# Expert MLP tile loop: new PSUM bank layout for the up and down projections, with matching waits on the tensor engine

A Trainium2 kernel in raw Bass, reviewed for correctness before it was run.

## The reference

~~~python
import numpy as np
import jax
import jax.numpy as jnp
def _softmax(x, axis=-1):
    return jax.nn.softmax(x, axis=axis)
def _gelu(x):
    return jax.nn.gelu(x, approximate=True)
def _silu(x):
    return jax.nn.silu(x)
def _sigmoid(x):
    return jax.nn.sigmoid(x)
def _layernorm(x, axis=-1, eps=1e-05):
    m = jnp.mean(x, axis=axis, keepdims=True)
    v = jnp.var(x, axis=axis, keepdims=True)
    return (x - m) / jnp.sqrt(v + eps)
def _scatter_add(tgt, idx, src, axis=0):
    return tgt.at[idx].add(src)
def _segment_sum(src, seg, n):
    return jax.ops.segment_sum(src, seg, n)
kernel_name = 'mk_gps_d1_gnn_r32_85af66'
def setup_inputs(seed: int=0):
    np.random.seed(seed)
    _w = jnp.asarray
    def _rec_inputs():
        import jax
        import jax.numpy as jnp
        _gk = jax.random.key(seed)
        x = -0.0002117 + 1 * jax.random.normal(jax.random.fold_in(_gk, 1), (3125, 256), jnp.float32)
        src = jax.random.randint(jax.random.fold_in(_gk, 2), (50000,), 0, 3125, jnp.int32)
        dst = jax.random.randint(jax.random.fold_in(_gk, 3), (50000,), 0, 3125, jnp.int32)
        _o = jnp.argsort(dst, stable=True)
        src = src[_o]
        dst = dst[_o]
        return (x, src, dst)
    x, src, dst = _rec_inputs()
    def _L0_gnn_setup():
        import jax, jax.numpy as jnp
        import numpy as np
        N_NODES = 3125
        N_EDGES = 50000
        NUM_CLASSES = 256
        HIDDEN = 128
        def _gcn_norm(edge_index, num_nodes):
            src, dst = (edge_index[0], edge_index[1])
            loop = jnp.arange(num_nodes, dtype=src.dtype)
            src = jnp.concatenate([src, loop])
            dst = jnp.concatenate([dst, loop])
            deg = jax.ops.segment_sum(jnp.ones_like(dst, dtype=jnp.float32), dst, num_segments=num_nodes)
            deg_inv_sqrt = jnp.where(deg > 0, jax.lax.rsqrt(deg), 0.0)
            norm = deg_inv_sqrt[src] * deg_inv_sqrt[dst]
            return (src, dst, norm)
        def _gcn_conv(x, W, b, src, dst, norm, num_nodes):
            h = x @ W
            msgs = h[src] * norm[:, None]
            out = jax.ops.segment_sum(msgs, dst, num_segments=num_nodes)
            return out + b
        key = jax.random.key(seed)
        k1, k2, k3, k4 = jax.random.split(key, 4)
        x = jax.random.normal(k1, (N_NODES, NUM_CLASSES), dtype=jnp.float32)
        edge_index = jax.random.randint(k2, (2, N_EDGES), 0, N_NODES, dtype=jnp.int32)
        W1 = jax.random.normal(k3, (NUM_CLASSES, HIDDEN), dtype=jnp.float32) / np.sqrt(NUM_CLASSES)
        b1 = jnp.zeros((HIDDEN,), dtype=jnp.float32)
        W2 = jax.random.normal(k4, (HIDDEN, NUM_CLASSES), dtype=jnp.float32) / np.sqrt(HIDDEN)
        b2 = jnp.zeros((NUM_CLASSES,), dtype=jnp.float32)
        return {'x': x, 'edge_index': edge_index, 'W1': W1, 'b1': b1, 'W2': W2, 'b2': b2}
    _L0_gnn_all = _L0_gnn_setup()
    _L0_gnn_in = {k: v for k, v in _L0_gnn_all.items() if k in ('W1', 'b1', 'W2', 'b2')}
    del _L0_gnn_all
    def _L0_mix_setup():
        import jax, jax.numpy as jnp
        import numpy as np
        DIM = 256
        HEADS = 4
        DIM_HEAD = 32
        NUM_MEM = 4
        HIDDEN = HEADS * DIM_HEAD
        SCALE = DIM_HEAD ** (-0.5)
        def rmsnorm(x, g):
            n = jnp.linalg.norm(x, axis=-1, keepdims=True)
            return x / jnp.maximum(n, 1e-12) * g * x.shape[-1] ** 0.5
        key = jax.random.key(seed)
        ks = jax.random.split(key, 8)
        B, N = (4, 512)
        return {'x': jax.random.normal(ks[0], (B, N, DIM), jnp.float32), 't': jax.random.normal(ks[1], (B,), jnp.float32), 'w_qkv': jax.random.normal(ks[2], (DIM, 3 * HIDDEN), jnp.float32) * 0.02, 'mem_kv': jax.random.normal(ks[3], (2, HEADS, DIM_HEAD, NUM_MEM), jnp.float32), 'w_out': jax.random.normal(ks[4], (HIDDEN, DIM), jnp.float32) * 0.02, 'b_out': jnp.zeros((DIM,), jnp.float32), 'g_out': jnp.ones((DIM,), jnp.float32), 'g_pre': jnp.ones((DIM,), jnp.float32)}
    _L0_mix_all = _L0_mix_setup()
    _L0_mix_in = {k: v for k, v in _L0_mix_all.items() if k in ('t', 'w_qkv', 'mem_kv', 'w_out', 'b_out', 'g_out', 'g_pre')}
    del _L0_mix_all
    def _L0_ffn_setup():
        import jax, jax.numpy as jnp
        import numpy as np
        NUM_EXPERTS = 8
        TOP_K = 2
        B, S, D = (8, 256, 256)
        def _moe(tokens, router_w, w1, b1, w2, b2):
            N = tokens.shape[0]
            E = router_w.shape[0]
            logits = tokens.astype(jnp.float32) @ router_w.astype(jnp.float32).T
            probs = jax.nn.softmax(logits, axis=-1)
            rw, re = jax.lax.top_k(probs, TOP_K)
            if TOP_K > 1:
                rw = rw / jnp.maximum(rw.sum(-1, keepdims=True), 1e-12)
            rw = rw.astype(tokens.dtype)
            combine = jnp.zeros((N, E), tokens.dtype).at[jnp.arange(N)[:, None], re].set(rw)
            out = tokens
            for e in range(E):
                h = jax.nn.gelu(tokens @ w1[e] + b1[e], approximate=False)
                y = h @ w2[e] + b2[e]
                out = out + combine[:, e:e + 1] * y
            return out
        key = jax.random.key(seed)
        ks = jax.random.split(key, 4)
        scale = 1.0 / np.sqrt(D).astype(np.float32)
        return {'input_embeddings': jax.random.normal(ks[0], (B, S, D), jnp.float32), 'router_w': jax.random.normal(ks[1], (NUM_EXPERTS, D), jnp.float32) * scale, 'w1': jax.random.normal(ks[2], (NUM_EXPERTS, D, D), jnp.float32) * scale, 'b1': jnp.zeros((NUM_EXPERTS, D), jnp.float32), 'w2': jax.random.normal(ks[3], (NUM_EXPERTS, D, D), jnp.float32) * scale, 'b2': jnp.zeros((NUM_EXPERTS, D), jnp.float32)}
    _L0_ffn_all = _L0_ffn_setup()
    _L0_ffn_in = {k: v for k, v in _L0_ffn_all.items() if k in ('router_w', 'w1', 'b1', 'w2', 'b2')}
    del _L0_ffn_all
    return {'x': x, 'src': src, 'dst': dst, 'L0_gnn_W1': _L0_gnn_in['W1'], 'L0_gnn_b1': _L0_gnn_in['b1'], 'L0_gnn_W2': _L0_gnn_in['W2'], 'L0_gnn_b2': _L0_gnn_in['b2'], 'L0_mix_t': _L0_mix_in['t'], 'L0_mix_w_qkv': _L0_mix_in['w_qkv'], 'L0_mix_mem_kv': _L0_mix_in['mem_kv'], 'L0_mix_w_out': _L0_mix_in['w_out'], 'L0_mix_b_out': _L0_mix_in['b_out'], 'L0_mix_g_out': _L0_mix_in['g_out'], 'L0_mix_g_pre': _L0_mix_in['g_pre'], 'L0_ffn_router_w': _L0_ffn_in['router_w'], 'L0_ffn_w1': _L0_ffn_in['w1'], 'L0_ffn_b1': _L0_ffn_in['b1'], 'L0_ffn_w2': _L0_ffn_in['w2'], 'L0_ffn_b2': _L0_ffn_in['b2']}
def reference(x, src, dst, L0_gnn_W1, L0_gnn_b1, L0_gnn_W2, L0_gnn_b2, L0_mix_t, L0_mix_w_qkv, L0_mix_mem_kv, L0_mix_w_out, L0_mix_b_out, L0_mix_g_out, L0_mix_g_pre, L0_ffn_router_w, L0_ffn_w1, L0_ffn_b1, L0_ffn_w2, L0_ffn_b2):
    import jax
    import jax.numpy as jnp
    def _L0_gnn_ref(x, edge_index, W1, b1, W2, b2):
        import jax, jax.numpy as jnp
        import numpy as np
        N_NODES = 3125
        N_EDGES = 50000
        NUM_CLASSES = 256
        HIDDEN = 128
        def _gcn_norm(edge_index, num_nodes):
            src, dst = (edge_index[0], edge_index[1])
            loop = jnp.arange(num_nodes, dtype=src.dtype)
            src = jnp.concatenate([src, loop])
            dst = jnp.concatenate([dst, loop])
            deg = jax.ops.segment_sum(jnp.ones_like(dst, dtype=jnp.float32), dst, num_segments=num_nodes)
            deg_inv_sqrt = jnp.where(deg > 0, jax.lax.rsqrt(deg), 0.0)
            norm = deg_inv_sqrt[src] * deg_inv_sqrt[dst]
            return (src, dst, norm)
        def _gcn_conv(x, W, b, src, dst, norm, num_nodes):
            h = x @ W
            msgs = h[src] * norm[:, None]
            out = jax.ops.segment_sum(msgs, dst, num_segments=num_nodes)
            return out + b
        n = x.shape[0]
        src, dst, norm = _gcn_norm(edge_index, n)
        h = jax.nn.relu(_gcn_conv(x, W1, b1, src, dst, norm, n))
        out = _gcn_conv(h, W2, b2, src, dst, norm, n)
        return out
    def _L0_mix_ref(x, t, w_qkv, mem_kv, w_out, b_out, g_out, g_pre):
        import jax, jax.numpy as jnp
        import numpy as np
        DIM = 256
        HEADS = 4
        DIM_HEAD = 32
        NUM_MEM = 4
        HIDDEN = HEADS * DIM_HEAD
        SCALE = DIM_HEAD ** (-0.5)
        def rmsnorm(x, g):
            n = jnp.linalg.norm(x, axis=-1, keepdims=True)
            return x / jnp.maximum(n, 1e-12) * g * x.shape[-1] ** 0.5
        b, n, c = x.shape
        xn = rmsnorm(x, g_pre)
        qkv = xn @ w_qkv
        q, k, v = jnp.split(qkv, 3, axis=-1)
        def to_heads(z):
            return z.reshape(b, n, HEADS, DIM_HEAD).transpose(0, 2, 3, 1)
        q, k, v = map(to_heads, (q, k, v))
        mk = jnp.broadcast_to(mem_kv[0], (b, HEADS, DIM_HEAD, NUM_MEM))
        mv = jnp.broadcast_to(mem_kv[1], (b, HEADS, DIM_HEAD, NUM_MEM))
        k = jnp.concatenate([mk, k], axis=-1)
        v = jnp.concatenate([mv, v], axis=-1)
        q = jax.nn.softmax(q, axis=-2) * SCALE
        k = jax.nn.softmax(k, axis=-1)
        context = jnp.einsum('bhdn,bhen->bhde', k, v)
        out = jnp.einsum('bhde,bhdn->bhen', context, q)
        out = out.transpose(0, 3, 1, 2).reshape(b, n, HIDDEN)
        out = rmsnorm(out @ w_out + b_out, g_out)
        return out + x
    def _L0_ffn_ref(input_embeddings, router_w, w1, b1, w2, b2):
        import jax, jax.numpy as jnp
        import numpy as np
        NUM_EXPERTS = 8
        TOP_K = 2
        B, S, D = (8, 256, 256)
        def _moe(tokens, router_w, w1, b1, w2, b2):
            N = tokens.shape[0]
            E = router_w.shape[0]
            logits = tokens.astype(jnp.float32) @ router_w.astype(jnp.float32).T
            probs = jax.nn.softmax(logits, axis=-1)
            rw, re = jax.lax.top_k(probs, TOP_K)
            if TOP_K > 1:
                rw = rw / jnp.maximum(rw.sum(-1, keepdims=True), 1e-12)
            rw = rw.astype(tokens.dtype)
            combine = jnp.zeros((N, E), tokens.dtype).at[jnp.arange(N)[:, None], re].set(rw)
            out = tokens
            for e in range(E):
                h = jax.nn.gelu(tokens @ w1[e] + b1[e], approximate=False)
                y = h @ w2[e] + b2[e]
                out = out + combine[:, e:e + 1] * y
            return out
        b, s, d = input_embeddings.shape
        tokens = input_embeddings.reshape(b * s, d)
        return _moe(tokens, router_w, w1, b1, w2, b2).reshape(b, s, d)
    edge_index = jnp.stack([src, dst])
    xn = _layernorm(x, axis=-1)
    x = x + _L0_gnn_ref(xn, edge_index, L0_gnn_W1, L0_gnn_b1, L0_gnn_W2, L0_gnn_b2) + _L0_mix_ref(xn[None], L0_mix_t, L0_mix_w_qkv, L0_mix_mem_kv, L0_mix_w_out, L0_mix_b_out, L0_mix_g_out, L0_mix_g_pre)[0]
    x = x + _L0_ffn_ref(_layernorm(x, axis=-1)[None], L0_ffn_router_w, L0_ffn_w1, L0_ffn_b1, L0_ffn_w2, L0_ffn_b2)[0]
    return x
_drawn_inputs = setup_inputs
def setup_inputs(seed=0):
    import zlib
    import numpy as np
    out = dict(_drawn_inputs(seed))
    spreads = {'L0_gnn_b1': (0.0, 0.297),
     'L0_gnn_b2': (0.0, 0.1),
     'L0_mix_b_out': (0.0, 0.1),
     'L0_mix_g_out': (1.0, 0.2),
     'L0_mix_g_pre': (1.0, 0.6),
     'L0_ffn_b1': (0.0, 0.522),
     'L0_ffn_b2': (0.0, 0.353)}
    factors = {'L0_mix_w_qkv': 8.0, 'L0_mix_mem_kv': 8.0, 'L0_mix_w_out': 8.0}
    for name, (base, spread) in spreads.items():
        noise = np.random.default_rng([zlib.crc32(name.encode()), seed]).standard_normal(out[name].shape)
        drawn = base * np.exp(spread * noise) if base else spread * noise
        out[name] = jnp.asarray(drawn.astype(out[name].dtype))
    for name, factor in factors.items():
        out[name] = (out[name] * factor).astype(out[name].dtype)
    return out
~~~

## The kernel before

This version failed with a data race:

~~~text
PsumBankConflict: PSUM bank conflict (core 0): Activation READ(psB) and the earlier PE WRITE(psB) both use PSUM bank 2, partitions 0-31, and nothing orders them: the earlier instruction is PE instruction #4142 and engine Activation is only synchronized with PE instructions through #4136. Two engines may not access one 2048-byte PSUM bank within the same 32-partition quadrant at the same time, reads included and whether or not their bytes overlap (here partitions 0-127 on PE and 0-127 on Activation): the bank is one single-ported RAM per partition and the hardware does not arbitrate. On trn2 the NEFF runs to completion and NRT reports TRAINIUM_NC_ERROR_TYPE_PSUM_COLLISION (NRT_EXEC_COMPLETED_WITH_ERR, code 1004), a colliding read can return corrupted data and a colliding Activation or DVE write is mostly dropped; measured for every pairing of a PE write, an Activation read or write and a DVE read or write in one block, clean across quadrants and across banks. Order the two with a semaphore wait, or put them on different banks. (neuron-cc's scheduler fences such pairs, in a pass concourse does not run; Tile serializes the accesses to each PSUM bank.)
Prior Instruction I-8880 :  PE Matmult out=[dt.float32@psB_set+256:[[1024, 128], [1, 256]]] in=[dt.float32r@xT_hi_set+256:[[1024, 128], [1, 256]], dt.float32r@w1_now_set+896:[[2048, 128], [1, 128]]] start_tensor_calc=False stop_tensor_calc=True tile_size=(128, 128) tile_position=(0, 0)  update:S[upped]++1
[cut]
~~~

Parts that the change does not touch are left out, as marked.

~~~python
from contextlib import ExitStack
import concourse.bass as bass
from concourse import mybir
ALU = mybir.AluOpType
ACT = mybir.ActivationFunctionType
AX = mybir.AxisListType
F32 = mybir.dt.float32
BF16 = mybir.dt.bfloat16
F16 = mybir.dt.float16
F32R = mybir.dt.float32r
I32 = mybir.dt.int32
P = 128
NODES, DIM, HID, EDGES = 3125, 256, 128, 50000
HEADS, HEAD_DIM, MEM = 4, 32, 4
EXPERTS = 8
W = 5
PT = 125
C = 5
SLOTS = C * W
WINDOWS = NODES // W
EDGE_TILES = -(-EDGES // P)
TCH = -(-EDGE_TILES // P)
TLAST = EDGE_TILES - (TCH - 1) * P
STEPS = 1024
CH = STEPS // P
KEYS = SLOTS * W
NO_NODE = 4000
NO_KEY = 1000.0
UNIT = 8
GROUP = 4
UNITS = P // UNIT
PAIR = 2
BUFFERS = 3
SPILLED = CH - BUFFERS
SECOND_ORDER = [*range(SPILLED, CH), *range(SPILLED)]
SUM_GROUPS = ((0, 1), (2, 3), (4,))
SG = len(SUM_GROUPS)
QKV = 3 * HID
ROW = DIM + EXPERTS + 1
SLOT = 256
REGION = -(-NODES // SLOT) * SLOT
MOE_TILES = (2 * NODES + EXPERTS * (SLOT - 1)) // SLOT
X_BUFS = 4
SKIP = 4095
assert SKIP >= NODES
assert EDGE_TILES + WINDOWS - 1 <= STEPS and SLOTS * PT == NODES
TILE_GROUPS = [(n, min(4, SLOTS - n)) for n in range(0, SLOTS, 4)]
# ... lines 48 to 60 left out
def gps_layer(nc, x, src, dst, gnn_w1, gnn_b1, gnn_w2, gnn_b2, w_qkv, mem_kv, w_out, b_out, g_out,
              g_pre, router_w, moe_w1, moe_b1, moe_w2, moe_b2, out):
    ctx = ExitStack()
    with ctx:
        def sb(name, shape, dt, scope=ctx):
            return scope.enter_context(nc.sbuf_tensor(name, shape, dt))
        def sem(name):
            return ctx.enter_context(nc.semaphore(name))
        psA, psB, psC, psD = (ctx.enter_context(nc.psum_tensor(f"ps{n}", [P, 1024], F32)) for n in "ABCD")
# ... lines 70 to 96 left out
        SUMS_BYTES = (2 * CH * W * HID * 2 + W * HID * 4 + W * P * 4)
        COUNTS_BYTES = KEYS * P * 2
        HOT_BYTES = 2 * UNIT * 2 * P * 2
        HS2_BYTES = SLOTS * 2 * HID * 2
        COUNTS_AT = SUMS_BYTES + HS2_BYTES + HOT_BYTES + 2 * 2 * HID * 4
# ... lines 102 to 186 left out
        slots = nc.dram_tensor("expert_slots", [EXPERTS * REGION + SLOT, ROW], F32).ap()
        kept = nc.dram_tensor("kept_counts", [SPILLED, P, P * KEYS], F16).ap()
# ... lines 189 to 353 left out
        TOKEN_PARTS = ((0, 0, W, psA[:, 0:W * P]), (1, 0, 3, psA[:, W * P:8 * P]), (1, 3, W, psC[:, DIM:2 * DIM]))
        LOGITS, RANKS, TOTAL = psC[0:PT, 512:512 + W * EXPERTS], psC[0:PT, 576:576 + W * EXPERTS], psC[0:1, 640:640 + EXPERTS]
        NODE_ORDER = (4, 0, 1, 2, 3)
# ... lines 357 to 369 left out
        def _(sp):
# ... lines 371 to 437 left out
            for t in range(-2, MOE_TILES):
                if t + 2 < MOE_TILES:
                    n = t + 2
                    at = sp.value_load(tab_r[0:1, n:n + 1], min_val=0, max_val=EXPERTS * REGION)
                    if n >= X_BUFS:
                        sp.wait_ge(slots_transposed, n - X_BUFS + 1)
                        sp.wait_ge(gate_ok, n - X_BUFS + 1)
                        sp.wait_ge(gate_row_ok, n - X_BUFS + 1)
                    sp.dma_start(xs[:, n % X_BUFS], slots[bass.ds(at, SLOT), :].rearrange("(p q) f -> p q f", q=2)).then_inc(slots_in[n % X_BUFS], 16)
                if t >= 0:
                    e = sp.value_load(tab_e[0:1, t:t + 1], min_val=0, max_val=EXPERTS - 1)
# ... lines 449 to 454 left out
        IN_W = 16 * 17
        IN_EDGES = 16 * 10
        @block.gpsimd
        def _(pool):
# ... lines 459 to 477 left out
            for c in range(C):
                pool.wait_ge(weights_in_row, c + 1)
                pool.wait_ge(place_ok, c + 1)
                for d in range(W):
                    for j in range(2):
                        n = W * c + d
                        pool.indirect_dma_start(slots[:, :], bass.IndirectOffsetOnAxis(place[0:PT, j, n:n + 1], 0), rows[0:PT, c % 2, d, :],
                                                None).then_inc(spread, 16)
            pool.wait_ge(stored, 32 * C)
            for t in range(MOE_TILES):
# ... lines 488 to 494 left out
        CONSTS = 9
        FIRST = 9
        assert FIRST + P // UNIT == SLOTS
        @block.vector
        def _(v):
# ... lines 500 to 504 left out
            st.did(v.tensor_scalar(prev_w[:], prev_dst[:], 1.0 / W, -0.4, ALU.mult, ALU.add))
            v.tensor_scalar(ident[:], ident_row[:], ident_col[:], None, ALU.is_equal).then_inc(ident_ok, 1)
            st.did(v.tensor_scalar(diag[:], ident_row[:], ident_col[:], 1.0 / P, ALU.is_equal, ALU.mult))
            st.wait()
# ... lines 509 to 531 left out
            v.wait_ge(q_spread, 2)
            v.scalar_tensor_tensor(r_in[:], outside[:], NO_KEY, psB[:], ALU.mult, ALU.add).then_inc(q_used, 1)
            v.wait_ge(q_spread, 3)
            v.scalar_tensor_tensor(key, outside[:].rearrange("p (g s) -> p g s", s=PAIR), NO_KEY,
                                   psC[:].rearrange("p (g s) -> p g s", s=PAIR), ALU.mult, ALU.add).then_inc(q_used, 1)
            v.wait_ge(q_spread, 4)
            v.tensor_copy(brow, psD[:].rearrange("p (g s) -> p g s", s=PAIR)).then_inc(q_used, 1)
            st.wait()
            for n in range(SLOTS):
                st.did(v.bn_aggr(mv[0:PT, n, :], stats[0:PT, n, :]))
            st.wait()
            v.tensor_scalar(small[0:PT, 2, :], mv[0:PT, :, 1], 1e-5, None, ALU.add).then_inc(var_ok, 1)
            v.wait_ge(std_ok, 1)
            st.did(v.reciprocal(rstd[0:PT, :], small[0:PT, 3, :]))
# ... lines 546 to 562 left out
            for d in range(W):
                v.tensor_scalar(r_hot[:, d, :], r_in[:], float(d), None, ALU.is_equal).then_inc(window_node_hot_ok, 1)
            v.wait_ge(q_spread, 5)
            st.did(v.tensor_tensor(w_of_s[:], s_of[:], psA[:, 0:CH], ALU.subtract))
            st.wait()
            for k in range(CH):
                v.tensor_scalar(sel[:, k, :], iota_s[:, 0:WINDOWS], w_of_s[:, k:k + 1], None, ALU.is_equal).then_inc(sel_ok, 1)
            v.wait_ge(step_degree_in, 1)
            v.tensor_copy(cnt[:], psA[:, 64:64 + CH * W]).then_inc(step_degree_ok, 1)
            v.wait_ge(degree_in, 1)
            v.tensor_scalar(small[0:PT, 0, :], psA[0:PT, 128:128 + SLOTS], 1.0, None, ALU.add).then_inc(degree_ok, 1)
            v.wait_ge(degree_root_ok, 1)
            v.reciprocal(dinv[0:PT, :], small[0:PT, 1, :]).then_inc(dinv_ok, 1)
# ... lines 576 to 651 left out
            def make_scale(layer):
# ... lines 653 to 655 left out
                v.wait_ge(max_in, layer + 1)
                st.did(v.tensor_reduce(top_hs[:, 0:1], psD[0:1, 768:768 + PT], AX.X, ALU.max))
                st.wait()
                st.did(v.tensor_scalar(top_hs[:, 0:1], top_hs[:, 0:1], 2.0 ** -90, None, ALU.max))
                st.wait()
                bits = top_hs[:, :].bitcast(I32)
                st.did(v.tensor_scalar(bits[:, 1:2], bits[:, 0:1], 0xFF << 23, None, ALU.bitwise_and))
                st.wait()
                st.did(v.tensor_scalar(bits[:, 2:3], bits[:, 1:2], -1.0, float((2 * 127 + 14) << 23), ALU.mult, ALU.add))
                st.did(v.tensor_scalar(bits[:, 3:4], bits[:, 1:2], float((14 - 7) << 23), None, ALU.subtract))
                st.wait()
                v.nop().then_inc(pow_ok, 1)
                v.wait_ge(pow_in, layer + 1)
                st.did(v.tensor_copy(scale[:, :], psD[:, 896:898]))
                st.wait()
                v.nop().then_inc(scale_ok, 1)
# ... lines 672 to 680 left out
            v.nop().then_inc(attention_dve, 1)
            v.tensor_copy(memvT[:, 0:P], psB[0:MEM, 256:256 + P]).then_inc(attention_dve, 1)
            st.did(v.tensor_copy(memkT[:], psB[0:MEM, 0:P]))
            st.wait()
            v.tensor_tensor(memkT[:], memkT[:], psA[0:MEM, 256:256 + HID], ALU.subtract).then_inc(attention_dve, 1)
# ... lines 686 to 692 left out
            v.wait_ge(attention_pe, 3)
            st.did(v.tensor_copy(ctx_sb[:], psB[:, 512:512 + P + 1]))
            st.wait()
            st.did(v.reciprocal(zinv[:], ctx_sb[:, P:P + 1]))
# ... lines 697 to 701 left out
            v.wait_ge(attention_pe, 4)
            v.tensor_copy(ctxT[:], psB[:, 0:P]).then_inc(attention_dve, 1)
            v.wait_ge(router_in, 1)
            v.tensor_copy(wr[:], psD[:, 0:2 * EXPERTS].rearrange("p (k e) -> p k e", k=2)).then_inc(router_ok, 1)
            v.tensor_copy(eb1[:], psD[:, 128:128 + 2 * EXPERTS]).then_inc(router_ok, 1)
            st.did(v.tensor_copy(eb2[:], eb2_raw[:]))
            st.wait()
            st.did(v.tensor_tensor(eb2[32:64, :], eb2_raw[32:64, :], eb2[32:64, :].bitcast(F32), ALU.subtract))
            v.wait_ge(attention_pe, 5)
            v.tensor_copy(wmix[:], psB[:, 256:256 + DIM]).then_inc(attention_dve, 1)
            for g, (n0, tiles) in enumerate(TILE_GROUPS):
                v.wait_ge(attended, g + 1)
                v.tensor_tensor(mix[0:PT, n0:n0 + tiles, :], (psC, psB)[g % 2][0:PT, 0:DIM * tiles].rearrange("p (t f) -> p t f", f=DIM),
                                bout_all[0:PT, :].unsqueeze(1).to_broadcast([PT, tiles, DIM]), ALU.add).then_inc(attended_ok, 1)
            v.wait_ge(attended_norm_ok, 1)
# ... lines 717 to 734 left out
            for layer in range(2):
# ... lines 736 to 766 left out
                if layer == 0:
                    for c in range(C):
                        v.wait_ge(hs_ok, c + (C + 1))
                        dv = dinv[0:PT, W * c:W * c + W].unsqueeze(2).to_broadcast([PT, W, HID])
                        v.wait_ge(merged, c + 1)
                        v.scalar_tensor_tensor(post_v, (psD, psA)[c % 2][0:PT, 0:W * HID].rearrange("p (d f) -> p d f", d=W), scale[0:PT, 1:2],
                                               hs[0:PT, W * c:W * c + W, :], ALU.mult, ALU.add).then_inc(merge_used, 1)
                        v.wait_ge(merge_used, c + 2)
# ... lines 775 to 783 left out
                    make_scale(1)
                    st.did(v.tensor_scalar(second_scale[0:PT, :], dinv[0:PT, :], scale[0:PT, 1:2], None, ALU.mult))
                    with v.Fori(0, C) as c:
                        hs_low(c, c + C)
            v.wait_ge(consts, CONSTS + 1)
            st.did(v.tensor_scalar(before[:], ident_row[:], ident_col[:], None, ALU.is_gt))
            st.did(v.tensor_scalar(all_ones[:], ident_row[:], 0.0, 1.0, ALU.mult, ALU.add))
            st.did(v.tensor_scalar(region_at[:], ident_row[:, 0:EXPERTS], float(REGION), None, ALU.mult))
            st.did(v.tensor_scalar(b2_ones[:], ident_row[0:64], 0.0, 1.0, ALU.mult, ALU.add))
            st.did(v.memset(passed[:], 0.0))
# ... lines 794 to 796 left out
            def router(c):
# ... lines 798 to 812 left out
                v.wait_ge(prob_exp, c + 1)
                st.did(v.tensor_scalar(gap[0:PT], odds[0:PT], 1.0, None, ALU.add))
                st.wait()
                st.did(v.reciprocal(share[0:PT, 0], gap[0:PT]))
# ... lines 817 to 835 left out
            for c in range(C):
# ... lines 837 to 850 left out
                st.wait()
                v.tensor_scalar(small[0:PT, 2, 0:W], mv[0:PT, 0:W, 1], 1e-5, None, ALU.add).then_inc(var_ok, 1)
                if c >= 2:
                    slot_places(c - 2)
# ... lines 855 to 877 left out
            v.wait_ge(total_in, 1)
            st.did(v.tensor_scalar(tiles_f[:], TOTAL, 1.0 / SLOT, 0.498, ALU.mult, ALU.add))
            st.wait()
            st.did(v.tensor_copy(tiles_i[:], tiles_f[:]))
# ... lines 882 to 888 left out
            st.did(v.tensor_tensor(past_e[:], tiles_end[:, :].unsqueeze(1).to_broadcast([1, MOE_TILES, EXPERTS]),
                                   ident_row[0:1, 0:MOE_TILES].unsqueeze(2).to_broadcast([1, MOE_TILES, EXPERTS]), ALU.is_le))
            st.wait()
            st.did(v.tensor_reduce(tile_e[:], past_e[:], AX.X, ALU.add))
            st.did(v.tensor_tensor(past_n[:], past_e[:], tiles_n[:, :].unsqueeze(1).to_broadcast([1, MOE_TILES, EXPERTS]), ALU.mult))
            st.wait()
            v.tensor_scalar(tab_e[:], tile_e[:], EXPERTS - 1.0, None, ALU.min).then_inc(table_ok, 1)
            st.did(v.tensor_reduce(tile_n[:], past_n[:], AX.X, ALU.add))
            st.wait()
            st.did(v.tensor_tensor(tile_n[:], ident_row[0:1, 0:MOE_TILES], tile_n[:], ALU.subtract))
            st.did(v.tensor_scalar(tile_at_r[:], tile_e[:], float(REGION), None, ALU.mult))
            st.wait()
            st.did(v.scalar_tensor_tensor(tile_at_r[:], tile_n[:], float(SLOT), tile_at_r[:], ALU.mult, ALU.add))
            st.wait()
            v.tensor_scalar(tab_r[:], tile_at_r[:], float(EXPERTS * REGION), None, ALU.min).then_inc(table_ok, 1)
            v.wait_ge(table_ok, 2)
            for t in range(-2, MOE_TILES):
                if t + 2 < MOE_TILES:
                    n = t + 2
                    e = v.value_load(tab_e[0:1, n:n + 1], min_val=0, max_val=EXPERTS - 1)
                    v.wait_ge(slots_high_ok, n + 1)
                    if n >= 2:
                        v.wait_ge(upped, 2 * n - 2)
                    v.tensor_tensor(xT_lo[:, n % 2], psA[:, 512 * (n % 2):512 * (n % 2) + 512].rearrange("p (k s) -> p k s", k=2),
                                    xT_hi[:, n % 2].bitcast(F32), ALU.subtract).then_inc(slots_low_ok, 1)
                    if n >= 2:
                        v.wait_ge(y_ok, 2 * n - 2)
                    if n >= 3:
                        v.wait_ge(added, 16 * 2 * (n - 2))
                    v.wait_ge(slots_in[n % X_BUFS], 16 * (n // X_BUFS + 1))
                    v.tensor_scalar(to_row[:, n % 3, :], xs[:, n % X_BUFS, :, DIM + EXPERTS], float(SKIP), None, ALU.add).then_inc(gate_row_ok, 1)
                    v.tensor_copy(gate[:, n % 2, :], xs[:, n % X_BUFS, :, bass.ds(DIM + e, 1)].rearrange("p q a -> p (q a)")).then_inc(gate_ok, 1)
                if 0 <= t + 1 < MOE_TILES:
                    n = t + 1
                    v.wait_ge(hidden_high_ok, n + 1)
                    v.tensor_tensor(h_lo[:, n % 2], g_sb[:, n % 2], h_hi[:, n % 2].bitcast(F32), ALU.subtract).then_inc(hidden_low_ok, 1)
                if t >= 0:
                    v.wait_ge(gate_ok, t + 1)
                    if t >= 3:
                        v.wait_ge(added, 16 * 2 * (t - 2))
                    for q in range(2):
                        v.wait_ge(down, 2 * t + q + 1)
                        v.tensor_scalar(y[:, t % 3, q, :], psC[:, 512 * (t % 2) + DIM * q:512 * (t % 2) + DIM * q + DIM], gate[:, t % 2, q:q + 1], None,
                                        ALU.mult).then_inc(y_ok, 1)
        @block.tensor
        def _(pe):
            pe.wait_ge(q_ready, 1)
            for q, ps in ((q_wt, psA), (q_r, psB), (q_key, psC), (q_b, psD)):
                for half in range(2):
                    for c in range(TCH):
                        k = P if c < TCH - 1 else TLAST
                        m = pe.matmul(ps[:, 512 * half:512 * half + 512], q[0:k, c, :], tile_at[0:k, c, 512 * half:512 * half + 512],
                                      start=(c == 0), stop=(c == TCH - 1))
                m.then_inc(q_spread, 1)
            pe.wait_ge(q_used, 1)
            for k in range(CH):
                for c in range(TCH):
                    n = P if c < TCH - 1 else TLAST
                    m = pe.matmul(psA[:, k:k + 1], tile_at[0:n, c, P * k:P * k + P], t_of16[0:n, c:c + 1], start=(c == 0), stop=(c == TCH - 1))
            m.then_inc(q_spread, 1)
            def degrees():
                pe.wait_ge(window_node_hot_ok, W)
                pe.wait_ge(sel_ok, CH)
                for k in range(CH):
                    for d in range(W):
                        m = pe.matmul(psA[:, 64 + W * k + d:65 + W * k + d], r_hot[:, d, P * k:P * k + P], ones16[:, 0:1], start=True, stop=True)
                m.then_inc(step_degree_in, 1)
                pe.wait_ge(step_degree_ok, 1)
                for c in range(C):
                    for k in range(CH):
                        m = pe.matmul(psA[0:PT, 128 + W * c:128 + W * c + W], sel[:, k, PT * c:PT * c + PT], cnt[:, W * k:W * k + W],
                                      start=(k == 0), stop=(k == CH - 1))
                m.then_inc(degree_in, 1)
            pe.wait_ge(ident_ok, 1)
            pe.wait_ge(q_used, 4)
            def transposes(n):
                pe.wait_ge(xn_ok, n + 1)
                if n >= 2:
                    pe.wait_ge(xn_transposed_ok, n - 1)
                for k in range(2):
                    m = pe.transpose(psB[:, 512 * (n % 2) + P * k:512 * (n % 2) + P * k + PT], xn[0:PT, n, P * k:P * k + P], ident[0:PT, 0:PT])
                m.then_inc(xn_transposed, 1)
            def project(n):
                if n == 0:
                    pe.wait_ge(wcat_ok, 2)
# ... lines 974 to 977 left out
                for k in range(2):
                    m = pe.matmul(psC[0:PT, 512 * (n % 2):512 * (n % 2) + 512], xnT[:, n % 2, k, :], wcat[:, k, :], start=(k == 0), stop=(k == 1))
                m.then_inc(projected, 1)
            def build(g, j, slot, ps):
# ... lines 982 to 992 left out
            for n in range(SLOTS):
# ... lines 994 to 998 left out
                if n >= FIRST:
                    for j in range(2):
                        g = 2 * (n - FIRST) + j
                        build(g, j, (n - FIRST) % 2, (psA, psD)[(n - FIRST) % 2])
            def spread_scale(layer):
                pe.wait_ge(max_ok, layer + 1)
                pe.transpose(psD[0:1, 768:768 + PT], hs_max[0:PT, 0:1], ident[0:PT, 0:PT]).then_inc(max_in, 1)
                pe.wait_ge(pow_ok, layer + 1)
                pe.matmul(psD[:, 896:898], ones_row[:, :], top_hs[:, 2:4], start=True, stop=True).then_inc(pow_in, 1)
            pe.wait_ge(attention_dve, 1)
            pe.wait_ge(counts_ok, UNITS)
            pe.transpose(psA[:, 0:PT], kmax[0:PT, :], ident[0:PT, 0:PT]).then_inc(attention_pe, 1)
            pe.wait_ge(attention_dve, 3)
            pe.wait_ge(projected_qkv_ok, SLOTS)
            pe.transpose(psB[0:MEM, 0:P], mem_k[:], ident[:, :])
            pe.transpose(psB[0:MEM, 256:256 + P], mem_v[:], ident[:, :])
            pe.matmul(psA[:, 256:256 + P], kmax_mat[:], ident[:, :], start=True, stop=True).then_inc(attention_pe, 1)
            spread_scale(0)
            pe.wait_ge(attention_dve, 9)
            for n in range(SLOTS):
                if n % W == 0:
                    pe.wait_ge(k_exp, n // W + 1)
                pe.matmul(psB[:, 512:512 + P + 1], qkv[0:PT, n, HID:2 * HID], qkv[0:PT, n, 2 * HID:3 * HID + 1], start=(n == 0), stop=False)
            pe.wait_ge(k_exp, C + 1)
            pe.matmul(psB[:, 512:512 + P + 1], memkT[:], memvT[:], start=False, stop=True).then_inc(attention_pe, 1)
            pe.wait_ge(attention_dve, 13)
            pe.transpose(psB[:, 0:P], ctx_m[:], ident[:, :]).then_inc(attention_pe, 1)
            pe.wait_ge(attention_dve, 14)
            pe.matmul(psB[:, 256:256 + DIM], ctxT[:], wout[:], start=True, stop=True).then_inc(attention_pe, 1)
            pe.wait_ge(q_done, C)
            def q_transposes(g):
# ... lines 1030 to 1032 left out
                for t in range(tiles):
                    m = pe.transpose(psD[:, 512 * (g % 2) + PT * t:512 * (g % 2) + PT * t + PT], qkv[0:PT, n0 + t, 0:HID], ident[0:PT, 0:PT])
                m.then_inc(q_transposed, 1)
            for k in range(2):
                pe.transpose(psD[:, EXPERTS * k:EXPERTS * k + EXPERTS], rw_nat[:, P * k:P * k + P], ident[0:EXPERTS, 0:EXPERTS])
            pe.transpose(psD[:, 128:128 + 2 * EXPERTS], eb1_nat[:], ident[0:2 * EXPERTS, 0:2 * EXPERTS]).then_inc(router_in, 1)
            pe.wait_ge(attention_pe, 5)
            pe.wait_ge(attention_dve, 15)
            pe.wait_ge(router_ok, 2)
            q_transposes(0)
            for g, (n0, tiles) in enumerate(TILE_GROUPS):
# ... lines 1044 to 1048 left out
                for t in range(tiles):
                    m = pe.matmul((psC, psB)[g % 2][0:PT, DIM * t:DIM * t + DIM], qT[:, g % 2, PT * t:PT * t + PT], wmix[:], start=True, stop=True)
                m.then_inc(attended, 1)
            SUM_LIST = [(g, a, d) for g, ds in enumerate(SUM_GROUPS) for a in range(SLOTS) for d in ds]
            def add_sum(buf, i, nth):
# ... lines 1054 to 1061 left out
                if a == SLOTS - 1 and last:
                    m.then_inc(summed, 1)
            def merge(c, used, ps=psD):
                pe.wait_ge(merge_used, used)
                for lo, hi in ((0, 512), (512, W * HID)):
# ... lines 1067 to 1074 left out
            for layer in range(2):
                if layer == 0:
                    for k in range(CH):
                        pe.wait_ge(counts_ok, UNITS * (k + 1))
                        due = 0
                        for j in range(2 * UNITS if k < CH - 1 else 0):
                            g = 2 * UNITS * (k + 1) + j
                            build(g, j, j // 2 % 2, (psA, psD)[j // 2 % 2])
                            while 2 * UNITS * due < (len(SUM_LIST) - 6) * (j + 1):
                                add_sum(k % BUFFERS, due, k)
# ... lines 1085 to 1089 left out
                    for c in range(C):
                        merge(c, max(c, 1), (psD, psA)[c % 2])
                else:
                    spread_scale(layer)
# ... lines 1094 to 1099 left out
            def merge_transposed(c):
                if c:
                    pe.wait_ge(second_sums_ok, 2 * c)
                for d in range(W):
                    o = psD[:, PT * d:PT * d + PT] if d < 4 else psD[:, 512:512 + PT]
                    for part in range(2):
                        pe.matmul(o, hs2[0:PT, W * c + d, part, :], diag[0:PT, 0:PT], start=part == 0, stop=False)
# ... lines 1107 to 1122 left out
            def token_transposes(c):
# ... lines 1124 to 1126 left out
                for j in range(2 * W):
                    if j == 8:
                        pe.wait_ge(second_ok, W * min(c + 1, C - 1) + 1)
                    o = psA[:, P * j:P * j + PT] if j < 8 else psC[:, DIM + P * (j - 8):DIM + P * (j - 8) + PT]
                    m = pe.transpose(o, rows[0:PT, c % 2, j % W, P * (j // W):P * (j // W) + P], ident[0:PT, 0:PT])
                m.then_inc(tok_transposed, 1)
            THREE = ((0, 0), (0, 1), (1, 0))
# ... lines 1134 to 1149 left out
                    m = pe.matmul(RANKS[:, EXPERTS * (d + 1):].rearrange("p (n e) -> p n e", e=EXPERTS), all_ones[0:PT, 0:PT],
                                  member[0:PT, d:d + 1, :].to_broadcast([PT, W - 1 - d, EXPERTS]), start=False, stop=d == W - 2, skip_group_check=True)
                m.then_inc(rank_in, 1)
            merge_transposed(0)
            for c in range(C):
                times_w2(c)
                if c >= 2:
                    ranks(c - 2)
                if c >= 1:
                    token_transposes(c - 1)
                if c < C - 1:
                    merge_transposed(c + 1)
                if c >= 1:
                    logits(c - 1)
            token_transposes(C - 1)
            ranks(C - 2)
            logits(C - 1)
            ranks(C - 1)
            pe.wait_ge(members_ok, C)
            pe.matmul(TOTAL, all_ones[0:PT, 0:1], passed[0:PT, :], start=True, stop=True).then_inc(total_in, 1)
            pe.wait_ge(w_lo_ok, 2)
            pe.wait_ge(b2_ok, 1)
            pe.wait_ge(table_ok, 2)
            pe.wait_ge(token_full_ok, 3 * C)
            pe.wait_ge(second_ok, W * C)
            def expert_of(n):
                return pe.value_load(tab_e[0:1, n:n + 1], min_val=0, max_val=EXPERTS - 1)
            for t in range(-2, MOE_TILES):
                if t + 2 < MOE_TILES:
                    n = t + 2
                    pe.wait_ge(slots_in[n % X_BUFS], 16 * (n // X_BUFS + 1))
                    if n >= 2:
                        pe.wait_ge(slots_low_ok, n - 1)
                    for q in range(2):
                        for k in range(2):
                            at = 512 * (n % 2) + SLOT * k + P * q
                            m = pe.transpose(psA[:, at:at + P], xs[:, n % X_BUFS, q, P * k:P * k + P], ident[:, :])
                    m.then_inc(slots_transposed, 1)
                if 0 <= t + 1 < MOE_TILES:
                    n = t + 1
                    pe.wait_ge(w1_now_in[n % 2], 32 * (n // 2 + 1))
                    pe.wait_ge(slots_low_ok, n + 1)
                    if n >= 2:
                        pe.wait_ge(hidden_ok, 2 * n - 2)
                    for h in range(2):
                        at = 512 * (n % 2) + SLOT * h
                        for i, (a, b) in enumerate(THREE):
                            for k in range(2):
                                m = pe.matmul(psB[:, at:at + SLOT], w1_now[:, n % 2, a, k, P * h:P * h + P],
                                              (xT_hi, xT_lo)[b][:, n % 2, k, :], start=(i == 0 and k == 0), stop=(i == 2 and k == 1))
                        m.then_inc(upped, 1)
                if t >= 0:
                    e = expert_of(t)
                    pe.wait_ge(hidden_low_ok, t + 1)
                    if t >= 2:
                        pe.wait_ge(y_ok, 2 * t - 2)
                    for q in range(2):
                        o = psC[:, 512 * (t % 2) + DIM * q:512 * (t % 2) + DIM * q + DIM]
                        pe.matmul(o, b2_ones[:, :], b2_both[:, bass.ds(e, 1), :].rearrange("p a f -> p (a f)"), start=True, stop=False)
                        for i, (a, b) in enumerate(THREE):
                            for k in range(2):
                                m = pe.matmul(o, (h_hi, h_lo)[a][:, t % 2, k, P * q:P * q + P],
                                              (w_hi, w_lo)[b][:, 1, bass.ds(e, 1), k, :].rearrange("p a f -> p (a f)"), start=False, stop=(i == 2 and k == 1))
                        m.then_inc(down, 1)
        @block.scalar
        def _(act):
            sa = Steps(act, scalar_done)
            act.wait_ge(var_ok, 1)
            act.activation(small[0:PT, 3, :], small[0:PT, 2, :], ACT.Sqrt).then_inc(std_ok, 1)
            act.wait_ge(xn_square_ok, 1)
            act.activation(xnorm[0:PT, :], xnorm[0:PT, :], ACT.Sqrt).then_inc(std_ok, 1)
            act.wait_ge(xnorm_ok, 1)
            def xn_copy(n):
                act.wait_ge(xn_transposed, n + 1)
                if n >= 2:
                    act.wait_ge(projected, n - 1)
                act.copy(xnT[:, n % 2, :, :], psB[:, 512 * (n % 2):512 * (n % 2) + 256].rearrange("p (k q) -> p k q", k=2)[:, :, 0:PT]).then_inc(xn_transposed_ok, 1)
            def q_exponential(c):
                act.wait_ge(q_sub, c + 1)
                act.activation(qkv[0:PT, W * c:W * c + W, 0:HID], qkv[0:PT, W * c:W * c + W, 0:HID], ACT.Exp).then_inc(q_exp, 1)
            def take_counts(unit):
                k, u = unit // UNITS, unit % UNITS
                if u == 0 and k == 2:
                    act.wait_ge(acc_mixed, C)
                if u == 0 and k >= BUFFERS:
                    act.wait_ge(summed, SG * (k - BUFFERS + 1))
                    act.wait_ge(kept_ok[k - BUFFERS], 16)
                act.wait_ge(built, 2 * unit + 2)
                act.copy(counts[:, k % BUFFERS, UNIT * u:UNIT * u + UNIT, :].rearrange("p (h s) j -> p h (s j)", h=2),
                         (psA, psD)[unit % 2][:, :].rearrange("p (h x) -> p h x", h=2)[:, :, 0:GROUP * KEYS]).then_inc(counts_ok, 1)
            xn_copy(0)
            for n in range(SLOTS):
                if n + 1 < SLOTS:
                    xn_copy(n + 1)
                act.wait_ge(projected, n + 1)
                act.copy(hs[0:PT, n, :], psC[0:PT, 512 * (n % 2):512 * (n % 2) + HID]).then_inc(projected_h_ok, 1)
                act.activation(qkv[0:PT, n, 0:QKV], psC[0:PT, 512 * (n % 2) + HID:512 * (n % 2) + 512], ACT.Copy,
                               scale=xnorm[0:PT, n:n + 1]).then_inc(projected_qkv_ok, 1)
                if n == FIRST - 4:
                    act.wait_ge(degree_ok, 1)
# ... lines 1250 to 1271 left out
            for g, (n0, tiles) in enumerate(TILE_GROUPS):
                act.wait_ge(q_transposed, g + 1)
                if g >= 2:
                    act.wait_ge(attended, g - 1)
                act.copy(qT[:, g % 2, 0:PT * tiles], psD[:, 512 * (g % 2):512 * (g % 2) + PT * tiles]).then_inc(q_transposed_ok, 1)
                if g >= 2:
                    squares(g - 2)
# ... lines 1279 to 1307 left out
            def agg_copy(c):
                act.wait_ge(merged, C + c + 1)
                act.wait_ge(second_in, c + 1)
                act.copy(aggT[:, 0:4, 0:PT], psD[:, 0:4 * PT].rearrange("p (d q) -> p d q", d=4)).then_inc(second_sums_ok, 1)
                act.copy(aggT[:, 4, 0:PT], psD[:, 512:512 + PT]).then_inc(second_sums_ok, 1)
            def std(c):
                act.wait_ge(var_ok, c + 2)
# ... lines 1315 to 1321 left out
                             ps.rearrange("p (d q) -> p d q", q=P)[:, :, 0:PT]).then_inc(token_full_ok, 1)
            def weights_high(i):
                act.wait_ge((in_w1, in_w2)[i], 16)
                act.copy(w_hi[:, i], w_raw[:, i]).then_inc(w_hi_ok, 1)
            def odds_exp(c):
                act.wait_ge(logit_ok, c + 1)
                act.activation(odds[0:PT], gap[0:PT], ACT.Exp).then_inc(prob_exp, 1)
            agg_copy(0)
            for c in range(C):
                std(c)
                if c >= 1:
                    token_copies(c - 1)
                if c < C - 1:
                    agg_copy(c + 1)
                if c == 1:
                    weights_high(1)
                if c >= 1:
                    odds_exp(c - 1)
            token_copies(C - 1)
            odds_exp(C - 1)
            act.wait_ge(merged, 2 * C)
            weights_high(0)
            act.preload_act_table(ACT.Gelu)
            act.wait_ge(router_ok, 2)
            act.wait_ge(table_ok, 2)
            for t in range(-2, MOE_TILES):
                if t + 2 < MOE_TILES:
                    n = t + 2
                    act.wait_ge(slots_transposed, n + 1)
                    if n >= 2:
                        act.wait_ge(upped, 2 * n - 2)
                    act.copy(xT_hi[:, n % 2], psA[:, 512 * (n % 2):512 * (n % 2) + 512].rearrange("p (k s) -> p k s", k=2)).then_inc(slots_high_ok, 1)
                if 0 <= t + 1 < MOE_TILES:
                    n = t + 1
                    e = act.value_load(tab_e[0:1, n:n + 1], min_val=0, max_val=EXPERTS - 1)
                    sa.did(act.copy(bias_now[:, n % 2, :], eb1[:, bass.ds(2 * e, 2)]))
                    sa.wait()
                    if n >= 2:
                        act.wait_ge(hidden_low_ok, n - 1)
                        act.wait_ge(down, 2 * n - 2)
                    for h in range(2):
                        act.wait_ge(upped, 2 * n + h + 1)
                        act.activation(g_sb[:, n % 2, h, :], psB[:, 512 * (n % 2) + SLOT * h:512 * (n % 2) + SLOT * h + SLOT], ACT.Gelu,
                                       bias=bias_now[:, n % 2, h:h + 1]).then_inc(hidden_ok, 1)
                    act.wait_ge(hidden_ok, 2 * n + 2)
                    act.copy(h_hi[:, n % 2], g_sb[:, n % 2]).then_inc(hidden_high_ok, 1)
_INS = ['x', 'src', 'dst', 'L0_gnn_W1', 'L0_gnn_b1', 'L0_gnn_W2', 'L0_gnn_b2', 'L0_mix_w_qkv', 'L0_mix_mem_kv', 'L0_mix_w_out',
        'L0_mix_b_out', 'L0_mix_g_out', 'L0_mix_g_pre', 'L0_ffn_router_w', 'L0_ffn_w1', 'L0_ffn_b1', 'L0_ffn_w2', 'L0_ffn_b2']
_OUTS = [((NODES, DIM), 'float32')]
def kernel(**inputs):
    import numpy as _np
    import concourse.bacc as _bacc
    from concourse import mybir as _mybir
    from concourse.bass_utils import run_bass_kernel_spmd as _run
    nc = _bacc.Bacc("TRN2", target_bir_lowering=False, num_devices=1)
    arrays, args = {}, []
    for name in _INS:
        a = _np.ascontiguousarray(inputs[name])
        arrays[f"in_{name}_dram"] = a
        args.append(nc.dram_tensor(f"in_{name}_dram", a.shape, _mybir.dt.from_np(a.dtype), kind="ExternalInput").ap())
    for i, (shape, dtype) in enumerate(_OUTS):
        dt = _mybir.dt.from_np(_np.dtype(dtype))
        args.append(nc.dram_tensor(f"out_{i}_dram", shape, dt, kind="ExternalOutput").ap())
    gps_layer(nc, *args)
    r = _run(nc, [arrays], core_ids=[0])
    got = tuple(r.results[0][f"out_{i}_dram"] for i in range(len(_OUTS)))
    return got[0]
~~~

## The change

The change removes the PSUM bank conflict in the expert loop by giving each half of a tile a bank of its own. The two hidden halves of the up projection now sit in the two banks of `psB`, and the tensor engine waits per half for the previous tile's Gelu. The two token halves of the down projection go to `psC` and `psD`, with the bank chosen by tile parity. This lets the scalar or vector engine read one half while the tensor engine fills the other.

~~~diff
--- before.py
+++ after.py
@@ -927,9 +927,9 @@
                     if t >= 3:
                         v.wait_ge(added, 16 * 2 * (t - 2))
                     for q in range(2):
                         v.wait_ge(down, 2 * t + q + 1)
-                        v.tensor_scalar(y[:, t % 3, q, :], psC[:, 512 * (t % 2) + DIM * q:512 * (t % 2) + DIM * q + DIM], gate[:, t % 2, q:q + 1], None,
+                        v.tensor_scalar(y[:, t % 3, q, :], (psC, psD)[q][:, 512 * (t % 2):512 * (t % 2) + DIM], gate[:, t % 2, q:q + 1], None,
                                         ALU.mult).then_inc(y_ok, 1)
         @block.tensor
         def _(pe):
             pe.wait_ge(q_ready, 1)
@@ -1188,12 +1188,12 @@
                 if 0 <= t + 1 < MOE_TILES:
                     n = t + 1
                     pe.wait_ge(w1_now_in[n % 2], 32 * (n // 2 + 1))
                     pe.wait_ge(slots_low_ok, n + 1)
-                    if n >= 2:
-                        pe.wait_ge(hidden_ok, 2 * n - 2)
                     for h in range(2):
-                        at = 512 * (n % 2) + SLOT * h
+                        at = 512 * h
+                        if n:
+                            pe.wait_ge(hidden_ok, 2 * n + h - 1)
                         for i, (a, b) in enumerate(THREE):
                             for k in range(2):
                                 m = pe.matmul(psB[:, at:at + SLOT], w1_now[:, n % 2, a, k, P * h:P * h + P],
                                               (xT_hi, xT_lo)[b][:, n % 2, k, :], start=(i == 0 and k == 0), stop=(i == 2 and k == 1))
@@ -1203,9 +1203,9 @@
                     pe.wait_ge(hidden_low_ok, t + 1)
                     if t >= 2:
                         pe.wait_ge(y_ok, 2 * t - 2)
                     for q in range(2):
-                        o = psC[:, 512 * (t % 2) + DIM * q:512 * (t % 2) + DIM * q + DIM]
+                        o = (psC, psD)[q][:, 512 * (t % 2):512 * (t % 2) + DIM]
                         pe.matmul(o, b2_ones[:, :], b2_both[:, bass.ds(e, 1), :].rearrange("p a f -> p (a f)"), start=True, stop=False)
                         for i, (a, b) in enumerate(THREE):
                             for k in range(2):
                                 m = pe.matmul(o, (h_hi, h_lo)[a][:, t % 2, k, P * q:P * q + P],
@@ -1360,9 +1360,9 @@
                         act.wait_ge(hidden_low_ok, n - 1)
                         act.wait_ge(down, 2 * n - 2)
                     for h in range(2):
                         act.wait_ge(upped, 2 * n + h + 1)
-                        act.activation(g_sb[:, n % 2, h, :], psB[:, 512 * (n % 2) + SLOT * h:512 * (n % 2) + SLOT * h + SLOT], ACT.Gelu,
+                        act.activation(g_sb[:, n % 2, h, :], psB[:, 512 * h:512 * h + SLOT], ACT.Gelu,
                                        bias=bias_now[:, n % 2, h:h + 1]).then_inc(hidden_ok, 1)
                     act.wait_ge(hidden_ok, 2 * n + 2)
                     act.copy(h_hi[:, n % 2], g_sb[:, n % 2]).then_inc(hidden_high_ok, 1)
 _INS = ['x', 'src', 'dst', 'L0_gnn_W1', 'L0_gnn_b1', 'L0_gnn_W2', 'L0_gnn_b2', 'L0_mix_w_qkv', 'L0_mix_mem_kv', 'L0_mix_w_out',
~~~

## The check

The check is the build for the chip, then a run in the instruction-level simulator with its race detector on. The run must end, and the outputs must be finite and agree with the reference within bounds. The ways it can end:

A. it passes
B. a data race: two accesses to the same memory (SBUF, PSUM or DRAM) that nothing orders, a PSUM bank conflict among them
C. a semaphore race: a wait that different increments can meet, or an increment or clear that is not ordered with a wait and can change what the wait sees
D. deadlock or hang: instructions wait on each other for ever, whether the build finds the cycle, the simulator stops, or the run times out
E. NaN or inf turns up in an output or on the way
F. wrong values: finite, but they differ from the reference by more than the check allows
G. a read of memory that was never written or still holds another tile's data, or an access out of bounds
H. the build refuses the kernel: no space, an operand or instruction that the hardware rules do not allow, or a check of the builder such as low-precision accumulation
I. the chip stops the program with an error

## The review, before the run

`psA` to `psD` hold 1024 fp32 columns each, so two banks each: A 0-1, B 2-3, C 4-5, D 6-7. `MOE_TILES` is (6250 + 2040)//256 = 32, and `t` runs from -2 to 31 on every engine but Pool, where it runs from 0 to 31.

**Up projection, `psB`.** PE writes half h of tile n at `512 * h`, bank 2+h. ACT reads it after `upped >= 2n+h+1`. Gelu (n, h) is increment 2n+h+1 of `hidden_ok`, so `pe.wait_ge(hidden_ok, 2 * n + h - 1)` is exactly Gelu (n-1, h). While ACT reads half 0, PE writes bank 3. The reported conflict is closed. The wait adds no cycle: Gelu(n-1) depends only on up(n-1) and older work.

**Down projection, `psC`/`psD`.** PE writes bank t%2 of `psC` for q=0 and of `psD` for q=1. DVE reads after `down >= 2t+q+1`. Reuse at t is held by `y_ok >= 2t-2`, which covers both halves of tile t-2. No two engines share a bank.

**First use of these banks.** `second_ok >= W*C`, `token_full_ok >= 3*C` and `table_ok >= 2` precede the loop and cover earlier reads of B, A and C. The last earlier readers of `psD` are the `agg_copy` calls. The second-layer multiply consumes `aggT`, so PE should already have waited for them; that wait is in omitted lines.

**`psA`.** PE transposes tile n into bank n%2, ACT copies it, and DVE reads only after `slots_high_ok`. PE reuses the bank after `slots_low_ok >= n-1`. Read against read is also ordered.

**SBUF operands.** `xT_hi` and `xT_lo` are held by `upped >= 2n-2`. `g_sb` and `h_hi` are held by `hidden_low_ok >= n-1` and `down >= 2n-2`. These are satisfiable and tight enough. Slices are 256 columns inside one bank, and start and stop flags are unchanged. Arithmetic is unchanged.

**The DVE stream against its own semaphore.** This place deserves the least trust. In trip t the first block has `n = t + 2` and, before writing `to_row` and `gate`, executes `if n >= 2: v.wait_ge(y_ok, 2 * n - 2)`. Substituting, it waits for `y_ok >= 2t+2`, which means both halves of tile t.

The only visible increments of `y_ok` are on DVE's own `v.tensor_scalar(y[:, t % 3, q, :], ...)`, at the end of the same trip. On reaching the wait, DVE has finished y for tiles 0..t-1, so the count is 2t.

At t=0 it waits for 2 with a count of 0. DVE runs its queue in order, so the increments behind the wait can never issue. The hazard is real, because `gate[:, n % 2, :]` of tile t+2 overwrites the gate that y(t) still needs. With two buffers and this program order, no semaphore value can resolve it.

The other engines follow:
- `slots_low_ok` reaches 3 before the DVE wait, so PE gets through up(2).
- h_lo(1) comes after the wait, so `hidden_low_ok` stays at 1.
- PE stops at down(1) on `hidden_low_ok >= 2`.
- ACT finishes Gelu(2) and stops on `slots_transposed >= 5`.

An earlier priming of `y_ok` in omitted lines could save it. However, PE's `y_ok >= 2t-2` is exact for a count starting at zero, so priming would break that guard. The earlier run's conflict sits on an even-parity tile, consistent with tile 0, so that run probably stopped before this wait mattered.

Traced up to the stall, tiles 0 to 2 show no unordered access, so a race is unlikely to be reported first.

Chances: A 6%, B 7%, C 1%, D 82%, E 0.5%, F 2%, G 0.5%, H 0.5%, I 0.5%.

Forecast: D

## The result

The version deadlocked.

~~~text
DeadlockException: Deadlock detected!
simulate(): machine quiescent with 5 timeline(s) still parked — deadlock:
  core 0 I-12064: parked on SemWait { wait: SyncWait { sync_type: semaphore, id: 184, ant_name: Some("slots_transposed"), wait_mode: sem_ge_imm, wait_value: Some(5), wait_reg: None }, receive_overhead_ns: 4 }
  core 0 I-13091: parked on SemWait { wait: SyncWait { sync_type: semaphore, id: 165, ant_name: Some("hidden_low_ok"), wait_mode: sem_ge_imm, wait_value: Some(2), wait_reg: None }, receive_overhead_ns: 12 }
  core 0 I-1496: parked on SemWait { wait: SyncWait { sync_type: semaphore, id: 196, ant_name: Some("y_ok"), wait_mode: sem_ge_imm, wait_value: Some(1), wait_reg: None }, receive_overhead_ns: 8 }
  core 0 I-321: parked on SemWait { wait: SyncWait { sync_type: semaphore, id: 193, ant_name: Some("gate_ok"), wait_mode: sem_ge_imm, wait_value: Some(3), wait_reg: None }, receive_overhead_ns: 0 }
  core 0 I-3253: parked on SemWait { wait: SyncWait { sync_type: semaphore, id: 196, ant_name: Some("y_ok"), wait_mode: sem_ge_imm, wait_value: Some(2), wait_reg: None }, receive_overhead_ns: 11 }
  Core 0: DVE waits for an instruction of its own.
  The program has branches, so an instruction said to be still to come may never run.
  Core 0: DVE is stuck at I-3253 (EventSemaphore, just before kernel.py:919): y_ok (Sem196) is 0 and must be >= 2. DVE I-3266 (TensorScalarPtr, kernel.py:931) would add 1, but comes 6 instructions after this wait, on the same engine; 63 more instructions would add to it.
  Core 0: PL is stuck at I-1496 (EventSemaphore, just before kernel.py:493): y_ok (Sem196) is 0 and must be >= 1. DVE I-3266 (TensorScalarPtr, kernel.py:931) would add 1, but comes 6 instructions after I-3253, where DVE is stuck; 63 more instructions would add to it.
  Core 0: ACT is stuck at I-12064 (EventSemaphore, just before kernel.py:1353): slots_transposed (Sem184) is 4 and must be >= 5. PE I-9026 (Matmult, kernel.py:1186) would add 1, but comes 23 instructions after I-13091, where PE is stuck; 27 more instructions would add to it.
  Core 0: SP is stuck at I-321 (EventSemaphore, just before kernel.py:446): gate_ok (Sem193) is 2 and must be >= 3. DVE I-3255 (TensorCopy, kernel.py:920) would add 1, but comes 3 instructions after I-3253, where DVE is stuck; 29 more instructions would add to it.
  Core 0: PE is stuck at I-13091 (FusedRegOps, just before kernel.py:1208): hidden_low_ok (Sem165) is 1 and must be >= 2. DVE I-3263 (TensorTensor, kernel.py:924) would add 1, but comes 4 instructions after I-3253, where DVE is stuck; 30 more instructions would add to it.
~~~

## The repair

A later version passed the same check. Against the failing version:

~~~diff
--- before.py
+++ after.py
@@ -899,39 +899,35 @@
             st.did(v.tensor_scalar(tile_at_r[:], tile_e[:], float(REGION), None, ALU.mult))
             st.wait()
             st.did(v.scalar_tensor_tensor(tile_at_r[:], tile_n[:], float(SLOT), tile_at_r[:], ALU.mult, ALU.add))
             st.wait()
             v.tensor_scalar(tab_r[:], tile_at_r[:], float(EXPERTS * REGION), None, ALU.min).then_inc(table_ok, 1)
             v.wait_ge(table_ok, 2)
             for t in range(-2, MOE_TILES):
                 if t + 2 < MOE_TILES:
                     n = t + 2
-                    e = v.value_load(tab_e[0:1, n:n + 1], min_val=0, max_val=EXPERTS - 1)
                     v.wait_ge(slots_high_ok, n + 1)
                     if n >= 2:
                         v.wait_ge(upped, 2 * n - 2)
                     v.tensor_tensor(xT_lo[:, n % 2], psA[:, 512 * (n % 2):512 * (n % 2) + 512].rearrange("p (k s) -> p k s", k=2),
                                     xT_hi[:, n % 2].bitcast(F32), ALU.subtract).then_inc(slots_low_ok, 1)
-                    if n >= 2:
-                        v.wait_ge(y_ok, 2 * n - 2)
-                    if n >= 3:
-                        v.wait_ge(added, 16 * 2 * (n - 2))
-                    v.wait_ge(slots_in[n % X_BUFS], 16 * (n // X_BUFS + 1))
-                    v.tensor_scalar(to_row[:, n % 3, :], xs[:, n % X_BUFS, :, DIM + EXPERTS], float(SKIP), None, ALU.add).then_inc(gate_row_ok, 1)
-                    v.tensor_copy(gate[:, n % 2, :], xs[:, n % X_BUFS, :, bass.ds(DIM + e, 1)].rearrange("p q a -> p (q a)")).then_inc(gate_ok, 1)
+                if t >= 0:
+                    e = v.value_load(tab_e[0:1, t:t + 1], min_val=0, max_val=EXPERTS - 1)
+                    if t >= 3:
+                        v.wait_ge(added, 16 * 2 * (t - 2))
+                    v.tensor_scalar(to_row[:, t % 3, :], xs[:, t % X_BUFS, :, DIM + EXPERTS], float(SKIP), None, ALU.add).then_inc(gate_row_ok, 1)
+                    v.tensor_copy(gate[:, t % 2, :], xs[:, t % X_BUFS, :, bass.ds(DIM + e, 1)].rearrange("p q a -> p (q a)")).then_inc(gate_ok, 1)
                 if 0 <= t + 1 < MOE_TILES:
                     n = t + 1
                     v.wait_ge(hidden_high_ok, n + 1)
                     v.tensor_tensor(h_lo[:, n % 2], g_sb[:, n % 2], h_hi[:, n % 2].bitcast(F32), ALU.subtract).then_inc(hidden_low_ok, 1)
                 if t >= 0:
                     v.wait_ge(gate_ok, t + 1)
-                    if t >= 3:
-                        v.wait_ge(added, 16 * 2 * (t - 2))
                     for q in range(2):
                         v.wait_ge(down, 2 * t + q + 1)
                         v.tensor_scalar(y[:, t % 3, q, :], (psC, psD)[q][:, 512 * (t % 2):512 * (t % 2) + DIM], gate[:, t % 2, q:q + 1], None,
                                         ALU.mult).then_inc(y_ok, 1)
         @block.tensor
         def _(pe):
             pe.wait_ge(q_ready, 1)
             for q, ps in ((q_wt, psA), (q_r, psB), (q_key, psC), (q_b, psD)):
                 for half in range(2):
~~~

## Which parts matter

Each of these was run through the same check:

- only the part of the repair at lines 914 to 920 (from `if n >= 2:`) of the failing version: passed the check
- only the part of the repair at lines 927 to 928 (from `if t >= 3:`) of the failing version: deadlocked, as before

## Why

**The fault.** The vector engine waits for its own later work. In its expert loop, `n = t + 2`, and the first block holds `if n >= 2:` / `v.wait_ge(y_ok, 2 * n - 2)`. Substituting gives `y_ok >= 2t + 2`, that is, both halves of tile t. The increments are on `v.tensor_scalar(y[:, t % 3, q, :], ...)`, further down in the same trip. So the wait comes first in code order and the increments come after it on the same engine.

At t = -2 the guard is false. At t = -1, n is 1 and it is false again. At t = 0, n is 2, so the wait asks for 2 while no y has been computed. The tool agrees: `y_ok (Sem196) is 0 and must be >= 2`, and the first increment "comes 6 instructions after this wait, on the same engine; 63 more instructions would add to it". One plus 63 is 64, two per tile for 32 tiles, so no other line feeds the semaphore.

**The other parked engines follow.**
- PE: h_lo of tile 1 is written in vector trip t = 0, after the blocked wait. `hidden_low_ok` stays at 1, and PE stops at `pe.wait_ge(hidden_low_ok, t + 1)` with t = 1.
- ACT: it stops at `slots_transposed` >= 5, tile 4. PE would transpose tile 4 in its trip t = 2, after the wait where it is stuck.
- SP: it needs `gate_ok` >= 3, tile 2. That copy follows the blocked wait.
- Pool: it needs `y_ok` >= 1. Its wait is in lines left out above.

**Where it came from.** The wait is in the earlier version too, untouched by the change. The earlier run stopped on the PSUM bank conflict in `psB` and never reported this wait. The new bank layout and the new `hidden_ok` waits did not cause the deadlock. The repair leaves both alone and passes.

**What the repair does.** The wait guarded a real overwrite. `gate` has two buffers, and in code order tile t+2's gate is written over tile t's before y of tile t reads it. Deleting only the wait would leave y scaled by another tile's gate (not run).

The repair at lines 914 to 920 moves the `to_row` and `gate` writes into an `if t >= 0:` block for tile t itself, with `e` loaded from `tab_e[0:1, t:t + 1]`. The last reader of `gate[:, t % 2, :]` is then y of tile t-2, two trips earlier on the same engine. The overwrite is gone, and the wait goes with it. This is a cure.

The dropped `slots_in` wait stays covered. Trip t-2 already waited `slots_high_ok` >= t+1, which follows ACT's copy, PE's transposes and PE's own `slots_in` wait for tile t.

That part alone passed, so it is sufficient. Dropping lines 927 to 928 alone deadlocked as before. That `added` wait repeats the one in the moved block. Removing the early `e = v.value_load(tab_e[0:1, n:n + 1], ...)` was not run alone, but the passing part left it in place, so its removal is tidying.

**Not settled.** No run shows what would happen with the wait merely deleted, or with three gate buffers and a looser wait.

## On a chip

The program would hang on a chip as well, because the wait and the only increments that can meet it sit on one engine in that order. In the Trainium skill, "TensorE: Matmul & The Clock Gate" says that the vector engine's queue is strictly first-in first-out, and "Debugging Trainium Hangs" lists an unsatisfiable set of semaphore waits as a cause of hangs. No chip run is shown.

## The review in hindsight

The review was right about both the letter and the cause. The deciding step was the substitution "it waits for `y_ok >= 2t+2`, which means both halves of tile t", followed by noticing that the only visible increments are "at the end of the same trip" on the same engine.

It also looked beyond the edited lines, which mattered because the blocking wait lies in unchanged code. It noted that the earlier run "probably stopped before this wait mattered".

Its predicted stops for PE (`hidden_low_ok >= 2`) and ACT (`slots_transposed >= 5`) match the tool. It kept open an earlier priming of `y_ok`. The tool's value of 0 and its total of 64 increments close that.

## What to carry to other kernels

For every semaphore that an engine waits on and is alone in raising, substitute the loop offset into the wait. Then check that enough increments come earlier in that engine's own program order. When a change clears an earlier stop, trace the unchanged code behind that stop too, because the earlier run says nothing about it. Where such a wait guards a buffer, moving the write after the last read can remove the need for it, as it did here.
